# A change to a kernel

A Trainium2 kernel in raw Bass for eight cores. Each change is traced through the code before it is run; then its result is given, and at the end why.

## The inputs

The reference program's inputs, by name, type and shape, before any split over the cores:

~~~text
L0_attn_x: float32 [2, 4096, 4096]
L0_attn_Wq: float32 [4096, 4096]
L0_attn_Wk: float32 [128, 4096]
L0_attn_Wv: float32 [128, 4096]
L0_attn_Wo: float32 [4096, 4096]
L0_ffn_base_W: float32 [4096, 4096]
L0_ffn_router_W: float32 [8, 4096]
L0_ffn_lora_A: float32 [8, 4096, 16]
L0_ffn_lora_B: float32 [8, 16, 4096]
~~~

## The kernel

This version passes the check below. Parts that the changes do not touch are left out, as marked.

~~~python
import contextlib
import math
import numpy as np
import concourse.bass as bass
import concourse.mybir as mybir
from concourse.bass_utils import run_bass_kernel_spmd
F32 = mybir.dt.float32
BF16 = mybir.dt.bfloat16
AF = mybir.ActivationFunctionType
ALU = mybir.AluOpType
AX = mybir.AxisListType
D = 4096
DH = 128
H = 32
TOWN = 1024
TEXT = 1536
NT = 8
NTX = 12
KT = 32
OC = 512
NSLAB = D // OC
EPS = 1e-5
SCALE = 1.0 / float(np.sqrt(DH))
NCORES = 8
ORDER = [2, 3, 4, 5, 6, 7, 8, 9, 0, 1, 10, 11]
NSTEP = 4 * H
FILL_STEPS = 122
NFILL = 56 * KT
LAST = [(6, 0), (6, 1), (6, 2), (7, 0), (6, 3), (7, 1), (6, 4), (7, 2), (6, 5), (7, 3), (6, 6), (7, 4), (6, 7), (7, 5), (7, 6), (7, 7)]
def place(n):
    if n < 112:
        return n // 8, n % 8
    return 8 + LAST[n - 112][0], LAST[n - 112][1]
def _rope_cache(S=4096, Dh=DH, base=10000.0):
    inv_freq = 1.0 / base ** (np.arange(0, Dh, 2, dtype=np.float32) / Dh)
    t = np.arange(S, dtype=np.float32)
    f = np.outer(t, inv_freq)
    cos = np.zeros((S, Dh), dtype=np.float32)
    sin = np.zeros((S, Dh), dtype=np.float32)
    cos[:, 0::2] = np.cos(f); cos[:, 1::2] = np.cos(f)
    sin[:, 0::2] = np.sin(f); sin[:, 1::2] = np.sin(f)
    return cos, sin
def q_unit(U):
    if U < 8:
        return U % 4, U // 4
    return U // 2, U % 2
def q_index(h, half):
    return half * 4 + h if h < 4 else 2 * h + half
def fill_upto(s):
    return min(NFILL, (NFILL * (s + 1) + FILL_STEPS - 1) // FILL_STEPS)
def rope_counts():
    before, after = [], []
    ready = done = 0
    for s in range(NSTEP):
        ready = 4 * (fill_upto(s) // KT)
        b = min(1, ready - done)
        a = min(2, ready - done - b)
        before.append((done, done + b))
        after.append((done + b, done + b + a))
        done += a + b
    return before, after, done
def build_program():
    nc = bass.Bass("TRN2", target_bir_lowering=False)
    def din(name, shape, dt=F32):
        return nc.dram_tensor(name, list(shape), dt, kind="ExternalInput").ap()
    x_ext = din("x_ext", (TEXT, D))
    wq_l = din("wq_l", (H, 128, KT, DH))
    wkv_l = din("wkv_l", (128, KT, 2 * DH))
    wo_l = din("wo_l", (NSLAB, 4, 128, 8, OC))
    base_l = din("base_l", (NSLAB, 4, 128, 8, OC))
    ar_l = din("ar_l", (128, KT, 136))
    b_l = din("b_l", (NSLAB, 128, OC))
    cosT = din("cosT", (DH, TOWN))
    sinS = din("sinS", (DH, TOWN))
    ck_l = din("ck_l", (NTX, 128, 2 * DH))
    kb_in = din("kb_in", (128, 2))
    alpha_in = din("alpha_in", (128, 4, 2, 2))
    identity = din("identity", (128, 128))
    out_hbm = nc.dram_tensor("out", [TOWN, D], F32, kind="ExternalOutput").ap()
    z_dram = nc.dram_tensor("z_scratch", [TOWN, D], BF16, kind="Internal").ap()
    xb_dram = nc.dram_tensor("xb_scratch", [TOWN, D], BF16, kind="Internal").ap()
    BASE = 16384 + 64
    RA = BASE
    RB = RA + 65536
    RING = RB + 65536
    MISC = RING + 7 * 8192
    def sb(name, shape, dt, off):
        return nc.alloc_sbuf_tensor_at(name, list(shape), dt, offset=off)
    identB = sb("identB", (128, 128), BF16, MISC)
    kb = sb("kb", (128, 2), F32, MISC + 256)
    alpha = sb("alpha", (128, 4, 2, 2), F32, MISC + 288)
    bnA = [sb(f"bnA_{i}", (128, 8, 6), F32, MISC + 352 + 192 * i) for i in range(2)]
    mv = [sb(f"mv_{i}", (128, 2), F32, MISC + 736 + 32 * i) for i in range(2)]
    ve = [sb(f"ve_{i}", (128, 1), F32, MISC + 800 + 32 * i) for i in range(2)]
    nm = [sb(f"nm_{i}", (128, 1), F32, MISC + 864 + 32 * i) for i in range(2)]
    rs = [sb(f"rs_{i}", (128, 1), F32, MISC + 928 + 32 * i) for i in range(2)]
    nmr = [sb(f"nmr_{i}", (128, 1), F32, MISC + 992 + 32 * i) for i in range(2)]
    mx8t = sb("mx8t", (128, NT), F32, MISC + 1056)
    nmx8 = sb("nmx8", (128, NT), F32, MISC + 1088)
    eps8 = sb("eps8", (128, NT), F32, MISC + 1120)
    ve8 = sb("ve8", (128, NT), F32, MISC + 1152)
    M1 = MISC + 1184
    xst = [sb(f"xst_{i}", (128, D), F32, RA + 16384 * i) for i in range(3)]
    wkv = sb("wkv", (128, KT, 2 * DH), BF16, RA + 49152)
    attn_T = sb("attn_T", (128, NT, H, 128), BF16, RA)
    ln2T = sb("ln2T", (128, NT, KT, 128), BF16, RA)
    ln1T = sb("ln1T", (128, KT, TOWN), BF16, RB)
    proj = sb("proj", (128, NT, D), BF16, RB)
    wq = [sb(f"wq_{i}", (128, KT, DH), BF16, RING + 8192 * i) for i in range(4)]
    R4 = RING + 4 * 8192
    cos_s = sb("cos_s", (128, TOWN), F32, R4)
    sin_s = sb("sin_s", (128, TOWN), F32, R4 + 4096)
    qT = [sb(f"qT_{i}", (128, TOWN), BF16, R4 + 8192 + 2048 * i) for i in range(5)]
    km1 = [sb(f"km1_{i}", (128, DH), BF16, R4 + 16384 + 512 * i) for i in range(2)]
    km2 = [sb(f"km2_{i}", (128, DH), BF16, R4 + 16384 + 256 + 512 * i) for i in range(2)]
    rt1 = [sb(f"rt1_{i}", (128, 512), BF16, R4 + 18432 + 2048 * i) for i in range(2)]
    rt2 = [sb(f"rt2_{i}", (128, 512), BF16, R4 + 18432 + 1024 + 2048 * i) for i in range(2)]
    ck = [sb(f"ck_{i}", (128, 2 * DH), F32, R4 + 22528 + 1024 * i) for i in range(2)]
    piece = [sb(f"piece_{i}", (128, 8, OC), BF16, RING + 8192 * i) for i in range(7)]
    ostage = [sb(f"ostage_{i}", (128, 1024), F32, RA + 4096 * i) for i in range(2 * NT)]
    krT = sb("krT", (128, TEXT), BF16, M1)
    v_sb = sb("v_sb", (128, NTX, DH + 1), BF16, M1 + 3072)
    xt = sb("xt", (128, D), BF16, M1 + 6176)
    hT = sb("hT", (128, KT, 128), BF16, M1 + 14368)
    sig = [sb(f"sig_{i}", (128, 6, 256), BF16, M1 + 6176 + 3072 * i) for i in range(3)]
    bl = [sb(f"bl_{i}", (128, NT, DH), BF16, M1 + 15392 + 2048 * i) for i in range(2)]
    U0 = M1 + 19488
    sm_s = [sb(f"sm_s{i}", (128, 2, 2), F32, U0 + 128 * i) for i in range(2)]
    sm_r = [sb(f"sm_r{i}", (128, 2, 2), F32, U0 + 32 + 128 * i) for i in range(2)]
    sm_u = [sb(f"sm_u{i}", (128, 2, 2), F32, U0 + 64 + 128 * i) for i in range(2)]
    sm_m = [sb(f"sm_m{i}", (128, 2), F32, U0 + 96 + 128 * i) for i in range(2)]
    b1 = [sb(f"b1_{i}", (128, DH), F32, U0 + 256 + 512 * i) for i in range(2)]
    b2 = [sb(f"b2_{i}", (128, DH), F32, U0 + 1280 + 512 * i) for i in range(2)]
    bnp = sb("bnp", (128, NT, 8, 6), F32, M1)
    mx8 = [sb(f"mx8_{i}", (128, 8), F32, M1 + 1536 + 32 * i) for i in range(2)]
    nm1 = [sb(f"nm1_{i}", (128, 1), F32, M1 + 1600 + 32 * i) for i in range(2)]
    e8 = [sb(f"e8_{i}", (128, 8), F32, M1 + 1664 + 32 * i) for i in range(2)]
    g8 = sb("g8", (128, 8), F32, M1 + 1728)
    gs = sb("gs", (128, 1), F32, M1 + 1760)
    rgs = sb("rgs", (128, 1), F32, M1 + 1792)
    w8 = sb("w8", (128, 8), F32, M1 + 1824)
    midg = sb("midg", (128, 128), BF16, M1 + 1856)
    cfin = [sb(f"cfin_{i}", (128, 1), F32, M1 + 2112 + 32 * i) for i in range(2)]
    r2s = sb("r2s", (128, NT), F32, M1 + 2176)
    ar_s = sb("ar_s", (128, KT, 136), BF16, M1 + 2272)
    midgT = sb("midgT", (128, NT, 128), BF16, M1 + 10976)
    bsl = [sb(f"bsl_{i}", (128, OC), BF16, M1 + 13024 + 1024 * i) for i in range(2)]
    xb = [sb(f"xb_{i}", (128, 2048), BF16, M1 + 15072 + 4096 * i) for i in range(2)]
    zst = [sb(f"zst_{i}", (128, 1024), BF16, M1 + 15072 + 2048 * i) for i in range(4)]
    piece_x = sb("piece_x", (128, 8, OC), BF16, M1 + 2272)
    rope_before, rope_after, rope_done = rope_counts()
    assert rope_done == 4 * 56
    with contextlib.ExitStack() as es:
        ps_all = es.enter_context(nc.psum_tensor("ps_all", [128, 4096], F32))
        ps = [ps_all[:, 512 * i:512 * (i + 1)] for i in range(8)]
        psT = [p.bitcast(BF16) for p in ps]
        GB = [ps[6], ps[7], ps[0], ps[1]]
        def sem(name):
            return nc.alloc_semaphore(name=name)
        s_x = [[sem(f"s_x{i}_{j}") for j in range(2)] for i in range(3)]
        s_const, s_rot, s_id, s_one = sem("s_const"), sem("s_rot"), sem("s_id"), sem("s_one")
        s_ck = [sem("s_ck0"), sem("s_ck1")]
        s_wkv = [sem(f"s_wkv{i}") for i in range(4)]
        s_wq = [sem(f"s_wq{i}") for i in range(4)]
        s_bn, s_mv, s_ve = sem("s_bn"), sem("s_mv"), sem("s_ve")
        s_ln, s_rs, s_nmr, s_app = sem("s_ln"), sem("s_rs"), sem("s_nmr"), sem("s_app")
        s_tp, s_tpe = sem("s_tp"), sem("s_tpe")
        s_kv, s_kr, s_vev, s_ktp, s_kte = sem("s_kv"), sem("s_kr"), sem("s_vev"), sem("s_ktp"), sem("s_kte")
        s_q, s_qr, s_qt = sem("s_q"), sem("s_qr"), sem("s_qt")
        s_sc, s_sig, s_av = sem("s_sc"), sem("s_sig"), sem("s_av")
        s_sum, s_rc, s_u, s_um = sem("s_sum"), sem("s_rc"), sem("s_u"), sem("s_um")
        s_b1, s_b2, s_bl = sem("s_b1"), sem("s_b2"), sem("s_bl")
        s_at = [sem("s_at0"), sem("s_at1")]
        s_w = [sem(f"s_w{i}") for i in range(7)]
        s_pc, s_g, s_ev, s_st = sem("s_pc"), sem("s_g"), sem("s_ev"), sem("s_st")
        s_ar = sem("s_ar")
        s_bsl = [sem("s_bsl0"), sem("s_bsl1")]
        s_xbd = sem("s_xbd")
        s_xb = [sem("s_xb0"), sem("s_xb1")]
        s_mv1, s_ve1, s_ln1, s_rs1, s_bi1 = sem("s_mv1"), sem("s_ve1"), sem("s_ln1"), sem("s_rs1"), sem("s_bi1")
        s_nmx, s_mx = sem("s_nmx"), sem("s_mx")
        s_tn, s_z, s_zb, s_mv2, s_v2, s_ln2, s_rs2 = sem("s_tn"), sem("s_z"), sem("s_zb"), sem("s_mv2"), sem("s_v2"), sem("s_ln2"), sem("s_rs2")
        s_sp0 = [sem(f"s_sp0_{i}") for i in range(NT)]
        s_sp1 = sem("s_sp1")
        s_lp, s_lpe = sem("s_lp"), sem("s_lpe")
        s_r, s_ga, s_ex, s_gv, s_mg, s_mt, s_mte = sem("s_r"), sem("s_ga"), sem("s_ex"), sem("s_gv"), sem("s_mg"), sem("s_mt"), sem("s_mte")
        s_fmv, s_fve, s_fln, s_frs, s_fc = sem("s_fmv"), sem("s_fve"), sem("s_fln"), sem("s_frs"), sem("s_fc")
        s_fo, s_add = sem("s_fo"), sem("s_add")
        s_zl = [sem(f"s_zl{i}") for i in range(4)]
        s_os = [[sem(f"s_os{t}_{k}") for k in range(4)] for t in range(NT)]
        s_wx = sem("s_wx")
        def ln1T_tile(k0, k1, i):
            if i < 8:
                return ln1T[:, k0:k1, i * 128:(i + 1) * 128]
            return hT[:, k0:k1, :]
        def stage(t, k):
            if k < 2:
                return ostage[2 * t + k]
            return ostage[2 * max(t - 1, 0) + k - 2]
        def slot_uses(g):
            return 16 * (g // 7 + 1)
        with nc.Block() as block:
            @block.sync
            def _(sync):
                def load_x(i):
                    e = ORDER[i]
                    for hf in range(2):
                        sync.dma_start(out=xst[i % 3][:, 2048 * hf:2048 * hf + 2048], in_=x_ext[e * 128:(e + 1) * 128, 2048 * hf:2048 * hf + 2048]).then_inc(s_x[i % 3][hf], 16)
                load_x(0)
                load_x(1)
                sync.dma_start(out=ck[0][:, :], in_=ck_l[0]).then_inc(s_ck[0], 16)
                sync.dma_start(out=ck[1][:, :], in_=ck_l[1]).then_inc(s_ck[1], 16)
                sync.dma_start(out=kb[:, :], in_=kb_in[:, :]).then_inc(s_const, 16)
                sync.dma_start(out=alpha[:, :, :, :], in_=alpha_in[:, :, :, :]).then_inc(s_const, 16)
                load_x(2)
                for i in range(3, NTX):
                    sync.wait_ge(s_app, 2 * (i - 2))
                    load_x(i)
                    if i == 4:
                        sync.dma_start(out=cos_s[:, :], in_=cosT[:, :]).then_inc(s_rot, 16)
                        sync.dma_start(out=sin_s[:, :], in_=sinS[:, :]).then_inc(s_rot, 16)
                for h in range(H):
                    sync.wait_ge(s_bl, 8 * (h + 1))
                    sync.dma_start_transpose(out=attn_T[:, :, h, :], in_=bl[h & 1][:, :, :].rearrange("p b d -> p (b d)")).then_inc(s_at[h & 1], 16)
                def load_xb(t, hf):
                    if t >= 1:
                        sync.wait_ge(s_z, 2 * (t - 1) + hf + 1)
                    sync.dma_start(out=xb[hf][:, :], in_=xb_dram[t * 128:(t + 1) * 128, 2048 * hf:2048 * hf + 2048]).then_inc(s_xb[hf], 16)
                def spill(t, hf):
                    sync.wait_ge(s_z, 2 * t + hf + 1)
                    sync.dma_start(out=z_dram[t * 128:(t + 1) * 128, 2048 * hf:2048 * hf + 2048], in_=proj[:, t, 2048 * hf:2048 * hf + 2048]).then_inc(s_sp1 if hf else s_sp0[t], 16)
                sync.wait_ge(s_xbd, 16 * NT)
                sync.wait_ge(s_g, 48)
                load_xb(0, 0)
                load_xb(0, 1)
                for t in range(NT):
                    for hf in range(2):
                        if t + 1 < NT:
                            load_xb(t + 1, hf)
                        spill(t, hf)
                for t in range(NT):
                    for k in range(4):
                        sync.wait_ge(s_add, 4 * t + k + 1)
                        sync.dma_start(out=out_hbm[t * 128:(t + 1) * 128, 1024 * k:1024 * k + 1024], in_=stage(t, k)[:, :]).then_inc(s_os[t][k], 16)
                for t in range(NT):
                    for k in range(4):
                        sync.wait_ge(s_os[t][k], 16)
            @block.gpsimd
            def _(gpsimd):
                gpsimd.dma_start(out=identB[:, :], in_=identity[:, :]).then_inc(s_id, 16)
                gpsimd.memset(v_sb[:, :, DH:DH + 1], 1.0).then_inc(s_one, 1)
                gpsimd.wait_ge(s_x[0][0], 16)
                gpsimd.wait_ge(s_x[0][1], 16)
                for p in range(4):
                    gpsimd.dma_start(out=wkv[:, 8 * p:8 * p + 8, :], in_=wkv_l[:, 8 * p:8 * p + 8, :]).then_inc(s_wkv[p], 16)
                for h in range(H):
                    if h < 4:
                        i = 2 + h
                        gpsimd.wait_ge(s_x[i % 3][1], 16 * (i // 3 + 1))
                    else:
                        gpsimd.wait_ge(s_q, q_index(h - 4, 1) + 1)
                    gpsimd.dma_start(out=wq[h & 3][:, :, :], in_=wq_l[h]).then_inc(s_wq[h & 3], 16)
                    if h >= 8 and h % 2 == 0 and h < 24:
                        t = (h - 8) // 2
                        gpsimd.dma_start(out=xb_dram[t * 128:(t + 1) * 128, :], in_=x_ext[(t + 2) * 128:(t + 3) * 128, :]).then_inc(s_xbd, 16)
                def load_piece(g):
                    if g < 4:
                        gpsimd.wait_ge(s_q, q_index(28 + g, 1) + 1)
                    elif g < 7:
                        gpsimd.wait_ge(s_qt, 64)
                        if g > 4:
                            gpsimd.wait_ge(s_sc, 3 * NSTEP)
                    else:
                        s, pc = (g - 7) // 4, (g - 7) % 4
                        if pc < 3:
                            gpsimd.wait_ge(s_pc, 3 * s + pc + 1)
                        else:
                            gpsimd.wait_ge(s_g, 8 * (s + 1))
                    src = wo_l[g // 4, g % 4] if g < 32 else base_l[(g - 32) // 4, g % 4]
                    gpsimd.dma_start(out=piece[g % 7][:, :, :], in_=src).then_inc(s_w[g % 7], 16)
                for g in range(63):
                    if 36 <= g < 39:
                        gpsimd.wait_ge(s_g, 65 + 2 * (g - 36))
                    load_piece(g)
                    if g == 48:
                        gpsimd.wait_ge(s_r, NT)
                        gpsimd.dma_start(out=piece_x[:, :, :], in_=base_l[7, 3]).then_inc(s_wx, 16)
                    if g == 7:
                        gpsimd.wait_ge(s_av, 2 * NSTEP)
                        gpsimd.dma_start(out=ar_s[:, :, :], in_=ar_l[:, :, :]).then_inc(s_ar, 16)
                    if g >= 32 and g % 4 == 2:
                        s = (g - 32) // 4
                        if s >= 2:
                            gpsimd.wait_ge(s_g, 64 + 8 * (s - 1))
                        gpsimd.dma_start(out=bsl[s & 1][:, :], in_=b_l[s]).then_inc(s_bsl[s & 1], 16)
                for t in range(NT):
                    gpsimd.wait_ge(s_sp0[t], 16)
                gpsimd.wait_ge(s_sp1, 16 * NT)
                for t in range(NT):
                    for k in range(4):
                        if t >= 1:
                            gpsimd.wait_ge(s_add, 4 * (t - 1) + k + 1)
                        gpsimd.dma_start(out=zst[k][:, :], in_=z_dram[t * 128:(t + 1) * 128, 1024 * k:1024 * k + 1024]).then_inc(s_zl[k], 16)
            @block.tensor
            def _(tensor):
                def transposes(i, g):
                    G = 4 * i + g
                    tensor.wait_ge(s_app, 2 * i + g // 2 + 1)
                    if G >= 2:
                        tensor.wait_ge(s_tpe, G - 1)
                    for k in range(8):
                        mm = tensor.transpose(psT[G & 1][:, k * 128:(k + 1) * 128], xt[:, (8 * g + k) * 128:(8 * g + k + 1) * 128], identB[:, :])
                    mm.then_inc(s_tp, 1)
                def q_matmul(U, k):
                    h, half = q_unit(U)
                    if k == 0:
                        tensor.wait_ge(s_wq[h & 3], 16 * (h // 4 + 1))
                        if U >= 2:
                            tensor.wait_ge(s_qr, U - 1)
                    mm = tensor.matmul(ps[6 + (U & 1)][:, :], wq[h & 3][:, k, :], ln1T[:, k, 512 * half:512 * half + 512], start=(k == 0), stop=(k == KT - 1))
                    if k == KT - 1:
                        mm.then_inc(s_q, 1)
                def kv_matmul(i, k):
                    if k == 0:
                        tensor.wait_ge(s_tpe, 4 * i + 4)
                        if i >= 2:
                            tensor.wait_ge(s_vev, i - 1)
                    if i == 0 and k % 8 == 0:
                        tensor.wait_ge(s_wkv[k // 8], 16)
                    mm = tensor.matmul(ps[2 + (i & 1)][:, 0:256], ln1T_tile(k, k + 1, i)[:, 0, :], wkv[:, k, :], start=(k == 0), stop=(k == KT - 1))
                    if k == KT - 1:
                        mm.then_inc(s_kv, 1)
                def kv(i):
                    for k in range(KT):
                        kv_matmul(i, k)
                def tile_with_query(i, U):
                    for k in range(KT):
                        if k in (0, 16):
                            transposes(i, k // 8)
                            transposes(i, k // 8 + 1)
                        q_matmul(U, k)
                def tile_with_kv(i):
                    for k in range(KT):
                        if k in (0, 16):
                            transposes(i, k // 8)
                            transposes(i, k // 8 + 1)
                        kv_matmul(i - 1, k)
                def k_transpose(i):
                    tensor.wait_ge(s_kr, 2 * i + 2)
                    if i >= 1:
                        tensor.wait_ge(s_kte, i)
                    tensor.matmul(ps[5][:, 0:128], km1[i & 1][:, :], identB[:, :], start=True, stop=False)
                    tensor.matmul(ps[5][:, 0:128], km2[i & 1][:, :], identB[:, :], start=False, stop=True).then_inc(s_ktp, 1)
                def score_unit(s, u):
                    h, c = s // 4, s % 4
                    if u == 0:
                        tensor.wait_ge(s_qt, q_index(h, c // 2) + 1)
                        if s < 4:
                            tensor.wait_ge(s_kte, 12 if c == 3 else 10)
                    if s >= 1:
                        tensor.wait_ge(s_sig, 3 * (s - 1) + u + 1)
                    for jj in range(2):
                        j = 2 * u + jj
                        mm = tensor.matmul(ps[u][:, jj * 256:(jj + 1) * 256], krT[:, 256 * c + 128 * j:256 * c + 128 * j + 128], qT[h % 5][:, 256 * c:256 * c + 256], start=True, stop=True)
                    mm.then_inc(s_sc, 1)
                def weighted(s):
                    h, c = s // 4, s % 4
                    if s == 0:
                        tensor.wait_ge(s_one, 1)
                        tensor.wait_ge(s_kte, NTX)
                        tensor.wait_ge(s_vev, NTX)
                    tensor.wait_ge(s_sig, 3 * s + 3)
                    for qh in range(2):
                        if s >= 1:
                            tensor.wait_ge(s_bl, 2 * (s - 1) + qh + 1)
                        for part in range(3):
                            for jj in range(2):
                                j = 2 * part + jj
                                mm = tensor.matmul(ps[4 + qh][:, 130 * part:130 * part + 129], sig[s % 3][:, j, qh * 128:(qh + 1) * 128], v_sb[:, 2 * c + j, :], start=(jj == 0), stop=(jj == 1))
                        mm.then_inc(s_av, 1)
                def group_matmul(n, k):
                    s, t = place(n)
                    g = 4 * s + k // 8
                    weights = piece_x if g == 63 else piece[g % 7]
                    if t == 0 and k % 8 == 0:
                        if g == 63:
                            tensor.wait_ge(s_wx, 16)
                        else:
                            tensor.wait_ge(s_w[g % 7], slot_uses(g))
                    if k == 0 and n >= 4:
                        tensor.wait_ge(s_ev, n - 3)
                    src = attn_T if n < 64 else ln2T
                    mm = tensor.matmul(GB[n % 4][:, :], src[:, t, k, :], weights[:, k % 8, :], start=(k == 0), stop=(n < 64 and k == KT - 1))
                    if t == 7 and k in (7, 15, 23):
                        mm.then_inc(s_pc, 1)
                    if n < 64 and k == KT - 1:
                        mm.then_inc(s_g, 1)
                def rider(n):
                    s, t = place(n)
                    s -= 8
                    if t == 0:
                        tensor.wait_ge(s_bsl[s & 1], 16 * (s // 2 + 1))
                    tensor.matmul(GB[n % 4][:, :], midgT[:, t, :], bsl[s & 1][:, :], start=False, stop=True).then_inc(s_g, 1)
                tensor.wait_ge(s_id, 16)
                for g in range(4):
# ... lines 406 to 433 left out
                for s in range(NSTEP):
                    m = fill_upto(s - 1) if s >= 1 else 0
                    end = fill_upto(s)
                    for u in range(3):
                        if s + 1 < NSTEP:
                            score_unit(s + 1, u)
                        stop = min(end, m + 5) if u < 2 else end
                        while m < stop:
                            q_matmul(8 + m // KT, m % KT)
# ... lines 443 to 462 left out
                def ln2_transposes(t, g):
                    G = 4 * t + g
                    tensor.wait_ge(s_z, 2 * t + g // 2 + 1)
                    if G >= 2:
                        tensor.wait_ge(s_lpe, G - 1)
                    for k in range(8):
                        mm = tensor.transpose(psT[2 + (G & 1)][:, k * 128:(k + 1) * 128], proj[:, t, (8 * g + k) * 128:(8 * g + k + 1) * 128], identB[:, :])
                    mm.then_inc(s_lp, 1)
# ... lines 471 to 476 left out
                def router(t):
                    if t == 0:
                        tensor.wait_ge(s_ar, 16)
                    if t >= 2:
                        tensor.wait_ge(s_mte, t - 1)
                    tensor.wait_ge(s_lpe, 4 * t + 4)
                    for k in range(KT):
                        mm = tensor.matmul(ps[4 + (t & 1)][:, 0:136], ln2T[:, t, k, :], ar_s[:, k, :], start=(k == 0), stop=(k == KT - 1))
                    mm.then_inc(s_r, 1)
                def mid_transpose(t):
                    tensor.wait_ge(s_mg, t + 1)
                    tensor.matmul(ps[4 + (t & 1)][:, 256:384], midg[:, :], identB[:, :], start=True, stop=True).then_inc(s_mt, 1)
                def base_first(t):
                    for k in range(KT):
                        if t < 4 and k in (0, 16):
                            ln2_transposes(t + 4, k // 8)
                            ln2_transposes(t + 4, k // 8 + 1)
                        group_matmul(64 + t, k)
                        if k == 23:
                            mid_transpose(t)
                    tensor.wait_ge(s_mte, t + 1)
                    rider(64 + t)
# ... lines 499 to 510 left out
            def _(vector):
                def stats(i):
# ... lines 513 to 515 left out
                    for j in range(8):
                        if j % 4 == 0:
                            vector.wait_ge(s_x[i % 3][j // 4], 16 * (i // 3 + 1))
                        op = vector.bn_stats(bnA[p][:, j, :], xst[i % 3][:, j * 512:(j + 1) * 512])
                    op.then_inc(s_bn, 1)
                    vector.wait_ge(s_bn, i + 1)
# ... lines 522 to 524 left out
                    vector.tensor_scalar(nm[p][:, :], mv[p][:, 0:1], -1.0, None, ALU.mult).then_inc(s_ve, 1)
                    if i < NT:
                        vector.tensor_scalar(mx8t[:, i:i + 1], mv[p][:, 0:1], 1.0, None, ALU.mult).then_inc(s_mx, 1)
                        vector.tensor_scalar(nmx8[:, i:i + 1], mv[p][:, 0:1], -1.0, None, ALU.mult).then_inc(s_nmx, 1)
                def k_rope(i):
                    p = i & 1
                    kbank = ps[2 + (i & 1)]
                    vector.wait_ge(s_kv, i + 1)
                    vector.wait_ge(s_ck[p], 16 * (i // 2 + 1))
                    if i >= 2:
                        vector.wait_ge(s_ktp, i - 1)
                    vector.tensor_mul(km1[p][:, :], kbank[:, 0:128], ck[p][:, 0:128]).then_inc(s_kr, 1)
                    vector.tensor_mul(km2[p][:, 0:64], kbank[:, 64:128], ck[p][:, 128:192])
                    vector.tensor_mul(km2[p][:, 64:128], kbank[:, 0:64], ck[p][:, 192:256]).then_inc(s_kr, 1)
                def rope_op(U, o):
# ... lines 540 to 552 left out
                    elif o == 2:
                        vector.tensor_mul(rt2[p][64:128, :], bank[0:64, :], sin_s[0:64, cols]).then_inc(s_qr, 1)
                    else:
                        vector.wait_ge(s_qr, U + 1)
                        if h >= 5:
# ... lines 558 to 569 left out
                for s in range(NSTEP):
# ... lines 571 to 592 left out
                    for m in range(*rope_after[s]):
                        rope_op(8 + m // 4, m % 4)
                def group_stats(n):
                    s, t = place(n)
                    s %= 8
                    vector.wait_ge(s_ev, n + 1)
                    vector.bn_stats(bnp[:, t, s, :], proj[:, t, s * OC:(s + 1) * OC]).then_inc(s_st, 1)
                for n in range(56):
                    group_stats(n)
                def small_1(t):
                    group_stats(56 + t)
                    vector.wait_ge(s_st, 57 + t)
                    vector.bn_aggr(mv[0][:, :], bnp[:, t, :, :]).then_inc(s_mv1, 1)
                    vector.wait_ge(s_mv1, t + 1)
                    if t >= 1:
                        vector.wait_ge(s_bi1, t)
                    vector.tensor_scalar(ve[0][:, :], mv[0][:, 1:2], EPS, None, ALU.add)
                    vector.tensor_scalar(nm[0][:, :], mv[0][:, 0:1], -1.0, None, ALU.mult).then_inc(s_ve1, 1)
                def residual(t, hf):
                    cols = slice(2048 * hf, 2048 * hf + 2048)
                    vector.wait_ge(s_xb[hf], 16 * (t + 1))
                    vector.wait_ge(s_tn, 2 * t + hf + 1)
                    vector.tensor_add(proj[:, t, cols], proj[:, t, cols], xb[hf][:, :]).then_inc(s_z, 1)
                def z_stats(t, hf):
                    vector.wait_ge(s_z, 2 * t + hf + 1)
                    for j in range(4 * hf, 4 * hf + 4):
                        op = vector.bn_stats(bnA[0][:, j, :], proj[:, t, 512 * j:512 * j + 512])
                    op.then_inc(s_zb, 1)
                    if hf == 1:
                        vector.wait_ge(s_zb, 2 * t + 2)
                        vector.bn_aggr(mv[1][:, :], bnA[0][:, :, :]).then_inc(s_mv2, 1)
                        vector.wait_ge(s_mv2, t + 1)
                        vector.tensor_scalar(eps8[:, t:t + 1], mv[1][:, 1:2], EPS, EPS, ALU.add, ALU.mult)
                        vector.tensor_scalar(ve8[:, t:t + 1], mv[1][:, 1:2], EPS, None, ALU.add).then_inc(s_v2, 1)
                def gate_a(t):
                    lg = ps[4 + (t & 1)][:, 128:136]
                    p = t & 1
                    vector.wait_ge(s_r, t + 1)
                    vector.max(mx8[p][:, :], lg).then_inc(s_ga, 1)
                    vector.wait_ge(s_ga, 2 * t + 1)
                    vector.wait_ge(s_rs2, t + 1)
                    vector.tensor_scalar(nm1[p][:, :], mx8[p][:, 0:1], r2s[:, t:t + 1], -1.0, ALU.mult, ALU.mult).then_inc(s_ga, 1)
                def gate_b(t):
                    bank = ps[4 + (t & 1)]
                    p = t & 1
                    vector.wait_ge(s_ex, t + 1)
                    vector.scalar_tensor_tensor(g8[:, :], bank[:, 128:136], mx8[p][:, 1:2], e8[p][:, :], ALU.is_ge, ALU.mult).then_inc(s_gv, 1)
                    vector.wait_ge(s_gv, 4 * t + 1)
                    vector.reduce_sum(gs[:, :], g8[:, :], AX.X).then_inc(s_gv, 1)
                    vector.wait_ge(s_gv, 4 * t + 2)
                    vector.reciprocal(rgs[:, :], gs[:, :]).then_inc(s_gv, 1)
                    vector.wait_ge(s_gv, 4 * t + 3)
                    vector.tensor_scalar(w8[:, :], g8[:, :], rgs[:, :], 2.0, ALU.mult, ALU.mult).then_inc(s_gv, 1)
                    vector.wait_ge(s_gv, 4 * t + 4)
                    if t >= 1:
                        vector.wait_ge(s_mt, t)
                    vector.tensor_tensor(midg[:, :].rearrange("p (e r) -> p e r", e=8), bank[:, 0:128].rearrange("p (e r) -> p e r", e=8), w8[:, :].unsqueeze(2).to_broadcast([128, 8, 16]), ALU.mult).then_inc(s_mg, 1)
                for t in range(NT):
                    small_1(t)
                    if t == 7:
                        gate_a(0)
                    if t >= 1:
                        early = t - 1 if t < 4 else 2 * t - 5
                        z_stats(early // 2, early % 2)
                    if t == 7:
                        gate_b(0)
                        gate_a(1)
                    residual(t, 0)
                    residual(t, 1)
                    if 4 <= t < 7:
                        z_stats(t - 2, 0)
                gate_b(1)
                z_stats(5, 0)
                z_stats(5, 1)
                gate_a(2)
                z_stats(6, 0)
                gate_b(2)
                z_stats(6, 1)
                gate_a(3)
                z_stats(7, 0)
                gate_b(3)
                z_stats(7, 1)
                for t in range(4, NT):
                    gate_a(t)
                    gate_b(t)
                for n in range(64, 112):
                    group_stats(n)
                def fin_stats(t, n):
                    p = t & 1
                    vector.wait_ge(s_st, n + 1)
                    vector.bn_aggr(mv[p][:, :], bnp[:, t, :, :]).then_inc(s_fmv, 1)
                    vector.wait_ge(s_fmv, t + 1)
                    if t >= 2:
                        vector.wait_ge(s_fc, t - 1)
                    vector.tensor_add(ve[p][:, :], mv[p][:, 1:2], eps8[:, t:t + 1])
                    vector.tensor_scalar(nm[p][:, :], mv[p][:, 0:1], -1.0, None, ALU.mult).then_inc(s_fve, 1)
                for n in range(112, 128):
                    s, t = place(n)
                    group_stats(n)
                    if s == 15:
                        fin_stats(t, n)
                        for k in range(4):
                            vector.wait_ge(s_zl[k], 16 * (t + 1))
                            vector.wait_ge(s_fo, 4 * t + k + 1)
                            vector.tensor_add(stage(t, k)[:, :], stage(t, k)[:, :], zst[k][:, :]).then_inc(s_add, 1)
            @block.scalar
            def _(scalar):
                def evict_v(i):
                    scalar.wait_ge(s_kr, 2 * i + 2)
                    scalar.activation(out=v_sb[:, ORDER[i], 0:DH], in_=ps[2 + (i & 1)][:, 128:256], func=AF.Copy).then_inc(s_vev, 1)
                    if i + 2 < NTX:
                        scalar.dma_start(out=ck[i & 1][:, :], in_=ck_l[i + 2]).then_inc(s_ck[i & 1], 16)
                def evict_k(i):
                    e = ORDER[i]
                    scalar.wait_ge(s_ktp, i + 1)
                    scalar.activation(out=krT[:, e * 128:(e + 1) * 128], in_=ps[5][:, 0:128], func=AF.Copy).then_inc(s_kte, 1)
                def rstd(k, p):
                    scalar.wait_ge(s_ve, k + 1)
                    scalar.activation(out=ve[p][:, :], in_=ve[p][:, :], func=AF.Ln).then_inc(s_ln, 1)
                    scalar.wait_ge(s_ln, k + 1)
                    scalar.activation(out=rs[p][:, :], in_=ve[p][:, :], func=AF.Exp, scale=-0.5).then_inc(s_rs, 1)
                    scalar.wait_ge(s_rs, k + 1)
                    scalar.activation(out=nmr[p][:, :], in_=nm[p][:, :], func=AF.Copy, scale=rs[p][:, :]).then_inc(s_nmr, 1)
                    scalar.wait_ge(s_nmr, k + 1)
                for i in range(NTX):
                    p = i & 1
                    rstd(i, p)
                    for hf in range(2):
                        if i >= 1:
                            scalar.wait_ge(s_tp, 4 * (i - 1) + 2 * hf + 2)
                        scalar.activation(out=xt[:, 2048 * hf:2048 * hf + 2048], in_=xst[i % 3][:, 2048 * hf:2048 * hf + 2048], func=AF.Identity, scale=rs[p][:, :], bias=nmr[p][:, :]).then_inc(s_app, 1)
                    for g in range(4):
                        G = 4 * i + g
                        scalar.wait_ge(s_tp, G + 1)
                        if i >= 9 and g == 0:
                            scalar.wait_ge(s_kv, i)
                        scalar.activation(out=ln1T_tile(8 * g, 8 * g + 8, i), in_=psT[G & 1][:, :], func=AF.Copy).then_inc(s_tpe, 1)
                    if i >= 1:
                        evict_v(i - 1)
                    if i >= 2:
                        evict_k(i - 2)
                evict_k(NTX - 2)
                evict_v(NTX - 1)
                def sigmoid(s, u):
                    scalar.wait_ge(s_sc, 3 * s + u + 1)
                    if s >= 3 and u == 0:
                        scalar.wait_ge(s_av, 2 * (s - 2))
                    b = 1 if s % 4 == 3 and u == 2 else 0
                    scalar.activation(out=sig[s % 3][:, 2 * u:2 * u + 2, :], in_=ps[u][:, :], func=AF.Sigmoid, scale=SCALE, bias=kb[:, b:b + 1]).then_inc(s_sig, 1)
                def first_part(s):
                    for qh in range(2):
                        if qh == 0:
                            scalar.wait_ge(s_u, s + 1)
                        if s >= 1:
                            scalar.wait_ge(s_b2, 2 * (s - 1) + qh + 1)
                        scalar.activation(out=b1[qh][:, :], in_=ps[4 + qh][:, 0:128], func=AF.Copy, scale=sm_u[s & 1][:, qh, 0:1]).then_inc(s_b1, 1)
                scalar.wait_ge(s_const, 32)
                for u in range(3):
                    sigmoid(0, u)
                evict_k(NTX - 1)
                for s in range(NSTEP):
                    if s + 1 < NSTEP:
                        sigmoid(s + 1, 0)
                    if s >= 1:
                        first_part(s - 1)
                    if s + 1 < NSTEP:
                        sigmoid(s + 1, 1)
                        sigmoid(s + 1, 2)
                first_part(NSTEP - 1)
                def evict(n):
                    s, t = place(n)
                    s %= 8
                    scalar.wait_ge(s_g, n + 1)
                    scalar.activation(out=proj[:, t, s * OC:(s + 1) * OC], in_=GB[n % 4][:, :], func=AF.Copy).then_inc(s_ev, 1)
                def evict_base(t):
                    scalar.wait_ge(s_sp0[t], 16)
                    evict(64 + t)
                for n in range(56):
                    evict(n)
                def centre(t):
                    scalar.wait_ge(s_ve1, t + 1)
                    scalar.activation(out=ve[0][:, :], in_=ve[0][:, :], func=AF.Ln).then_inc(s_ln1, 1)
                    scalar.wait_ge(s_ln1, t + 1)
                    scalar.activation(out=rs[0][:, :], in_=ve[0][:, :], func=AF.Exp, scale=-0.5).then_inc(s_rs1, 1)
                    scalar.wait_ge(s_rs1, t + 1)
                    scalar.activation(out=nmr[0][:, :], in_=nm[0][:, :], func=AF.Identity, scale=rs[0][:, :], bias=nmx8[:, t:t + 1]).then_inc(s_bi1, 1)
                    scalar.wait_ge(s_bi1, t + 1)
                    for hf in range(2):
                        cols = slice(2048 * hf, 2048 * hf + 2048)
                        scalar.activation(out=proj[:, t, cols], in_=proj[:, t, cols], func=AF.Identity, scale=rs[0][:, :], bias=nmr[0][:, :]).then_inc(s_tn, 1)
                def ln2_evict(t, g):
                    G = 4 * t + g
                    scalar.wait_ge(s_lp, G + 1)
                    scalar.activation(out=ln2T[:, t, 8 * g:8 * g + 8, :], in_=psT[2 + (G & 1)][:, :], func=AF.Copy).then_inc(s_lpe, 1)
                def gate_scale(t):
                    scalar.wait_ge(s_v2, t + 1)
                    if t >= 1:
                        scalar.wait_ge(s_rs2, t)
                    scalar.activation(out=ve[1][:, :], in_=ve8[:, t:t + 1], func=AF.Ln).then_inc(s_ln2, 1)
                    scalar.wait_ge(s_ln2, t + 1)
                    scalar.activation(out=r2s[:, t:t + 1], in_=ve[1][:, :], func=AF.Exp, scale=-0.5).then_inc(s_rs2, 1)
                def gate_exp(t):
                    p = t & 1
                    scalar.wait_ge(s_ga, 2 * t + 2)
                    scalar.activation(out=e8[p][:, :], in_=ps[4 + p][:, 128:136], func=AF.Exp, scale=r2s[:, t:t + 1], bias=nm1[p][:, :]).then_inc(s_ex, 1)
                def evict_mid(t):
                    scalar.wait_ge(s_mt, t + 1)
                    scalar.activation(out=midgT[:, t, :], in_=ps[4 + (t & 1)][:, 256:384], func=AF.Copy).then_inc(s_mte, 1)
                scalar.wait_ge(s_nmx, NT)
                for t in range(3):
                    evict(56 + t)
# ... lines 804 to 853 left out
                for n in range(72, 112):
                    if n == 96:
                        scalar.wait_ge(s_sp1, 16 * NT)
                    evict(n)
                def finish(t):
                    p = t & 1
                    if t == 0:
                        scalar.wait_ge(s_mx, NT)
                    scalar.wait_ge(s_fve, t + 1)
                    scalar.activation(out=ve[p][:, :], in_=ve[p][:, :], func=AF.Ln).then_inc(s_fln, 1)
# ... lines 864 to 868 left out
                    for k in range(4):
                        if k >= 2 and t < 2:
                            scalar.wait_ge(s_os[0][k - 2 if t == 0 else k], 16)
                        elif k >= 2:
                            scalar.wait_ge(s_os[t - 1][k - 2], 16)
                        scalar.activation(out=stage(t, k)[:, :], in_=proj[:, t, 1024 * k:1024 * k + 1024], func=AF.Identity, scale=rs[p][:, :], bias=cfin[p][:, :]).then_inc(s_fo, 1)
                for n in range(112, 128):
                    s, t = place(n)
# ... lines 877 to 886 left out
    def slabs(w):
        return np.ascontiguousarray(w.T.reshape(4, 8, 128, NSLAB, OC).transpose(3, 0, 2, 1, 4))
# ... lines 889 to 901 left out
    for core in range(NCORES):
# ... lines 903 to 931 left out
def kernel(**inputs):
    in_maps = _host_inputs(inputs)
    nc = build_program()
    res = run_bass_kernel_spmd(nc, in_maps, core_ids=list(range(NCORES)))
    out = np.empty((2, 4096, D), dtype=np.float32)
    for core in range(NCORES):
        b, q = core // 4, core % 4
        out[b, 1024 * q:1024 * (q + 1)] = res.results[core]["out"]
    return out
~~~

## The check

Each version is built for the chip and then run in the instruction-level simulator with its race detector on. The run must end, and the outputs must be finite and agree with the reference within bounds. A version can fail by a data race, a semaphore race, a deadlock, NaN or inf, wrong values, a read of memory that it has not written, or a refusal by the build. The simulator fills memory that was never written with NaN and refuses most reads of bytes that still belong to an earlier tile.

## Change 1, to the kernel above

~~~diff
--- before.py
+++ after.py
@@ -26,7 +26,7 @@
 NSTEP = 4 * H
 FILL_STEPS = 122
 NFILL = 56 * KT
-LAST = [(6, 0), (6, 1), (6, 2), (7, 0), (6, 3), (7, 1), (6, 4), (7, 2), (6, 5), (7, 3), (6, 6), (7, 4), (6, 7), (7, 5), (7, 6), (7, 7)]
+LAST = [(6, 0), (6, 1), (6, 2), (7, 0), (7, 1), (7, 2), (6, 3), (7, 3), (6, 4), (7, 4), (6, 5), (7, 5), (6, 6), (7, 6), (6, 7), (7, 7)]
 def place(n):
     if n < 112:
         return n // 8, n % 8
@@ -147,6 +147,7 @@
     bsl = [sb(f"bsl_{i}", (128, OC), BF16, M1 + 13024 + 1024 * i) for i in range(2)]
     xb = [sb(f"xb_{i}", (128, 2048), BF16, M1 + 15072 + 4096 * i) for i in range(2)]
     zst = [sb(f"zst_{i}", (128, 1024), BF16, M1 + 15072 + 2048 * i) for i in range(4)]
+    zre = [sb(f"zre_{i}", (128, D), BF16, RA + 8192 * i) for i in range(NT - 3)]
     piece_x = sb("piece_x", (128, 8, OC), BF16, M1 + 2272)
     rope_before, rope_after, rope_done = rope_counts()
     assert rope_done == 4 * 56
@@ -189,6 +190,7 @@
         s_zl = [sem(f"s_zl{i}") for i in range(4)]
         s_os = [[sem(f"s_os{t}_{k}") for k in range(4)] for t in range(NT)]
         s_wx = sem("s_wx")
+        s_zr = [sem(f"s_zr{i}") for i in range(NT - 3)]
         def ln1T_tile(k0, k1, i):
             if i < 8:
                 return ln1T[:, k0:k1, i * 128:(i + 1) * 128]
@@ -296,11 +298,15 @@
                 for t in range(NT):
                     gpsimd.wait_ge(s_sp0[t], 16)
                 gpsimd.wait_ge(s_sp1, 16 * NT)
-                for t in range(NT):
+                for t in range(3):
                     for k in range(4):
                         if t >= 1:
                             gpsimd.wait_ge(s_add, 4 * (t - 1) + k + 1)
                         gpsimd.dma_start(out=zst[k][:, :], in_=z_dram[t * 128:(t + 1) * 128, 1024 * k:1024 * k + 1024]).then_inc(s_zl[k], 16)
+                for t in range(3, NT):
+                    for k in range(4):
+                        gpsimd.wait_ge(s_os[t - 2][k], 16)
+                    gpsimd.dma_start(out=zre[t - 3][:, :], in_=z_dram[t * 128:(t + 1) * 128, :]).then_inc(s_zr[t - 3], 16)
             @block.tensor
             def _(tensor):
                 def transposes(i, g):
@@ -688,13 +694,21 @@
                     vector.tensor_scalar(nm[p][:, :], mv[p][:, 0:1], -1.0, None, ALU.mult).then_inc(s_fve, 1)
                 for n in range(112, 128):
                     s, t = place(n)
-                    group_stats(n)
+                    if n < 127:
+                        group_stats(n)
+                    else:
+                        vector.wait_ge(s_g, 128)
+                        vector.bn_stats(bnp[:, 7, 7, :], GB[n % 4][:, :]).then_inc(s_st, 1)
                     if s == 15:
                         fin_stats(t, n)
                         for k in range(4):
-                            vector.wait_ge(s_zl[k], 16 * (t + 1))
+                            if t < 3:
+                                vector.wait_ge(s_zl[k], 16 * (t + 1))
+                            else:
+                                vector.wait_ge(s_zr[t - 3], 16)
                             vector.wait_ge(s_fo, 4 * t + k + 1)
-                            vector.tensor_add(stage(t, k)[:, :], stage(t, k)[:, :], zst[k][:, :]).then_inc(s_add, 1)
+                            addend = zst[k][:, :] if t < 3 else zre[t - 3][:, 1024 * k:1024 * k + 1024]
+                            vector.tensor_add(stage(t, k)[:, :], stage(t, k)[:, :], addend).then_inc(s_add, 1)
             @block.scalar
             def _(scalar):
                 def evict_v(i):
~~~

### Trace

1. Diff inventory, in order.
   - `LAST` is reordered: (7,0), (7,1), (7,2) now sit at n=115, 116, 117. After that (6,t) and (7,t) alternate from t=3.
   - `zre` adds five (128, 4096) BF16 buffers at `RA + 8192*i`, each 8192 bytes per partition.
   - `s_zr` adds five semaphores.
   - gpsimd: `zst` loads only for t<3. For t=3..7, one full-row load into `zre[t-3]` follows four waits on `s_os[t-2][k]`.
   - vector: n=127 takes `bn_stats` from `GB[3]`=`ps[1]` after `s_g`>=128. The addend comes from `zre` when t>=3.

2. `LAST` against the weights. Does slab 15, starting three groups after n=112, find its pieces?
   - At n=115, g=60, 61, 62 use slots 4, 5, 6, and g=63 uses `piece_x`.
   - Their loads wait on `s_pc`>=41, `s_pc`>=42 and `s_g`>=112. Slab 13 and n=111 meet all of these.
   - Slab 14 uses slots 0 to 3, which no later load touches.
   - `bsl[1]` for s=7 waits `s_g`>=112, past its earlier user s=5.
   - All sixteen pairs occur once and (6,t) precedes (7,t), so `fin_stats(t, n)` still has eight entries of `bnp[:, t]`. The `s_pc` order, (6,7) then (7,7), is kept.

3. `LAST` against the statistics buffers. Are three consecutive finishes safe with two copies?
   - `fin_stats(2)` overwrites `ve[0]` and `nm[0]` only after `s_fc`>=1.
   - t still rises 0 to 7, so the `s_fve`, `s_fo` and `s_add` counts keep their meaning.
   - Part of `finish` and the tail of the final scalar loop are left out; their exact interleaving is not guessed at.

4. `zre` addresses. `zre[j]` covers exactly `ostage[2j]`, `ostage[2j+1]` and `ln2T[:, j]`, which is also 8192 bytes.
   - Its users as a stage are (j,0), (j,1) and (j+1,2), (j+1,3); for j=0 also (0,2), (0,3).
   - With t=j+3 the load waits on all `s_os[j+1][k]`.
   - First trip, t=3: `s_os[1][2]` and `s_os[1][3]` close the last use of `ostage[0]` and `ostage[1]`. Before that use, `finish(1)` waited `s_os[0][2]` and `s_os[0][3]`, and `finish(0)` waited `s_os[0][0]` and `s_os[0][1]`.
   - Middle trip, t=5: `zre[2]` covers `ostage[4]` and `ostage[5]`. Their last users (3,2) and (3,3) wrote after `s_os[2][0]` and `s_os[2][1]`, and the load waits on row 3.
   - Last trip, t=7: `zre[4]` covers `ostage[8]` and `ostage[9]`, last used by (5,2) and (5,3), and the load waits on row 5.
   - The highest byte is RA+40960, inside the 65536-byte region.

5. Can a matmul still read `ln2T[:, j]` when `zre[j]` lands? The last reader is (7,j). Its `s_g` leads to eviction, statistics, `s_fve`, the finish, the add and the store, and so to the `s_os` wait. The chain closes it.
   Does a later stage write hit a live `zre[j]`? `finish(t)` writes `ostage[2t..2t+1]` and `ostage[2(t-1)..]`, while `zre[t-3]` holds `ostage[2(t-3)..]`. For t=7 these are 14, 15, 12, 13 against 8, 9. No overlap.

6. The moved reads. The z rows are complete in DRAM because gpsimd waits every `s_sp0[t]`>=16 and `s_sp1`>=128 first.
   - Each `s_zr` is used by one DMA and waited at 16. The Trainium skill's DMA page says only the full 16 means all data has landed, and it is the full count that is awaited.
   - `zst` keeps the `s_add` wait for t=1, 2, and the limit `16 * (t + 1)` is at most 48, matching three loads.
   - The column slice `1024*k` matches the old chunk.

7. Could the new waits form a cycle? The load for t needs stores of row t-2, which need adds of row t-2, which need `zre[t-5]` or `zst`. Row indices strictly fall, ending at the unconditional t=0 loads. Sync stores in t, k order and its store loop does not wait directly on gpsimd. No cycle. Semaphores: about 142 plus 5, below the 256 on the core, of which some are reserved.

8. The n=127 statistics: `vector.wait_ge(s_g, 128)` then `vector.bn_stats(bnp[:, 7, 7, :], GB[n % 4][:, :])`.
   - 127 % 4 = 3 gives `ps[1]`, and the 128th `s_g` increment is the rider of n=127. The bank is therefore complete and holds the (7,7) result.
   - One PSUM input, 512 fp32 elements, SBUF output: legal, finite and close to the BF16-rounded statistics.
   - `s_st` still reaches 128 and `fin_stats(7, 127)` waits for it.

9. Who else uses `ps[1]` at that moment? `evict(n)` on the scalar engine does `scalar.wait_ge(s_g, n + 1)` then reads `GB[n % 4][:, :]` into `proj`. For n=127 that is the same `s_g`>=128 and the same bank, all 128 partitions.
   - The call site lies in left-out lines. But `finish(7)` reads `proj[:, 7, 3072:4096]`, the printed writer of slab 15 there is `evict`, and the diff changes no scalar line.
   - The old `group_stats(127)` waited `s_ev`>=128 and read `proj`, so vector never touched this bank.
   - The new branch drops that wait, and nothing printed makes scalar wait for vector's `s_st`=128 before the eviction.

10. Is this harmless because both are reads? As values, yes: neither alters the bank. As access, no. The Trainium skill's PSUM page says ScalarE and VectorE on one bank and quadrant at once collide, two reads included, and that readers mostly get wrong data. Both engines are released by the same increment, and both have only small work left by then, since the final group is 32 matmuls plus the rider. Overlap is the expected schedule. What stays uncertain is whether the detector reports a read beside a read.

11. Weighing. The reuse of RA closes through `gpsimd.wait_ge(s_os[t - 2][k], 16)`, and the new order closes through the existing counts. The only open place is `ps[1]` at n=127, where vector `bn_stats` and scalar `evict` start on one increment with no order between them. If the detector covers bank conflicts between reads, this is met first; otherwise nothing else found would stop a pass. The forecast is a PSUM bank conflict, held with moderate confidence.

Verdict before the run: it fails with a data race (chance of passing: 45 in 100).

### Result

The version failed with a data race.

~~~text
PsumBankConflict: PSUM bank conflict (core 0): DVE READ(ps_all) and the earlier Activation READ(ps_all) both use PSUM bank 1, partitions 0-31, and nothing orders them: the earlier instruction is Activation instruction #1063 and engine DVE is only synchronized with Activation instructions through #1062.
Prior Instruction I-18375 : ACT Activation out=[dt.bfloat16@proj_69_set+32256:[[32768, 128], [1, 512]]] in=[dt.float32@ps_all_set+512:[[4096, 128], [1, 512]], 0, 1, 0] func=ActivationFunctionType.Copy  update:S[s_ev]++1
Current Instruction I-15971 : DVE BNStats out=[dt.float32@bnp_135_set+378:[[384, 128], [1, 6]]] in=[dt.float32@ps_all_set+512:[[4096, 128], [1, 512]]]  update:S[s_st]++1
~~~

## Trying a fix

Steps 9 and 10 found it: DVE I-15971 is `bn_stats` for n=127, and Activation I-18375 (#1063) is the eviction, likely `evict(127)`, both on bank 1. The eviction must wait for `s_st` at 128. `finish(7)` also lost its indirect `s_ev` wait and needs one.

~~~diff
--- before.py
+++ after.py
@@ -778,4 +778,6 @@
                     s %= 8
                     scalar.wait_ge(s_g, n + 1)
+                    if n == 127:
+                        scalar.wait_ge(s_st, 128)
                     scalar.activation(out=proj[:, t, s * OC:(s + 1) * OC], in_=GB[n % 4][:, :], func=AF.Copy).then_inc(s_ev, 1)
                 def evict_base(t):
@@ -875,4 +877,6 @@
                         scalar.wait_ge(s_mx, NT)
                     scalar.wait_ge(s_fve, t + 1)
+                    if t == NT - 1:
+                        scalar.wait_ge(s_ev, 128)
                     scalar.activation(out=ve[p][:, :], in_=ve[p][:, :], func=AF.Ln).then_inc(s_fln, 1)
                     scalar.wait_ge(s_fln, t + 1)
~~~

Vector's direct PSUM statistics stay first; the eviction follows, and `finish(7)` waits for its write to `proj`. The risk is a cycle: vector waits for `s_fo`>=28 before n=127. DVE was synchronized through #1062 but not #1063, so those `finish(6)` activations precede the eviction. The other prior wait, `s_ev`>=127, also needs only earlier evictions. `s_st` totals exactly 128. Left-out scalar lines leave modest doubt; passing is likely. Chance of passing: 91 in 100.

The patched version passed the check.

The patched version passed in the simulator but was not run on a chip. It cures the fault and keeps the PSUM statistics, giving up their overlap with the last eviction. The `s_ev` wait was not tested alone; it holds all four parts of `finish(7)`, though only k=3 reads the evicted columns. The try's "needs one" is not shown. The patch would deadlock if the last eviction came after `finish(7)` in ScalarE's program, so it comes before. `finish(7)` then waits through `s_fln` for its own Ln, which is queued behind that eviction, so the two may already be ordered without the `s_ev` wait. The try's "The other prior wait" is false: before the statistics of n=127 vector also waits, among others, on `s_fc`, `s_zr[3]` and `s_g`. In the printed lines none of these needs the last eviction.

## Why change 1 failed

The deciding rule is in the Trainium skill's PSUM page: two engines must not access one bank and quadrant at once, reads included. Before the change, `group_stats(n)` waited for `s_ev` and read `proj` in SBUF, so VectorE stayed off the bank. On a chip the statistics and the evicted tile would be at risk whenever the two reads overlap; their timing on a chip was not run.

The trace in hindsight. The forecast was right, and step 9 decided it.

Recounted: slots 4, 5 and 6, the waits `s_pc`>=41 and 42, and 142 plus 5 semaphores all hold. Step 4's "highest byte" is one too high: RA+40960 is the end of `zre[4]`, whose last byte is RA+40959, which harms nothing.

Step 9 saw the dropped `s_ev` wait but not its second use: through `s_st` and `s_fve` it also placed the last eviction's write to `proj` before `finish(7)` read it. No run showed a fault there.

The result settles step 10's doubt: the detector reports a read beside a read. Step 10's "Overlap is the expected schedule" is an unproved timing guess (not run). The patched version keeps `zre` and the new `LAST`, which supports steps 2 to 7 in the simulator only.

To carry over. When a VectorE read is moved from an evicted SBUF copy back to the PSUM bank, check that ScalarE's eviction of that bank is ordered with it by a semaphore. A shared wait on the matmul does not order the two reads. The same check applies to any two accesses, by different engines, to one bank and quadrant. Check also which later reads relied on the dropped wait.
